# A change to a kernel

A Trainium2 kernel in raw Bass for eight cores. Each change is traced through the code before it is run; then its result is given, and at the end why.

## The inputs

From the reference program:

~~~python
kernel_name = 'mk_vit_tower_d1_tok_img768_r4_cf57db'
~~~

The reference program's inputs, by name, type and shape, before any split over the cores:

~~~text
x: float32 [32, 96, 96, 3]
L0_tok_W: float32 [768, 192]
L0_tok_b: float32 [192]
L0_tok_emb_table: float32 [38, 192]
L0_attn_w_qkv: float32 [576, 192]
L0_attn_w_proj: float32 [192, 192]
L0_attn_b_proj: float32 [192]
L0_ffn_ln1_g: float32 [192]
L0_ffn_ln1_b: float32 [192]
L0_ffn_in_proj_w: float32 [576, 192]
L0_ffn_in_proj_b: float32 [576]
L0_ffn_out_proj_w: float32 [192, 192]
L0_ffn_out_proj_b: float32 [192]
L0_ffn_ln2_g: float32 [192]
L0_ffn_ln2_b: float32 [192]
L0_ffn_router_w: float32 [8, 192]
L0_ffn_router_b: float32 [8]
L0_ffn_w1: float32 [8, 192, 768]
L0_ffn_b1: float32 [8, 768]
L0_ffn_w2: float32 [8, 768, 192]
L0_ffn_b2: float32 [8, 192]
~~~

## The kernel

This version passes the check below. Parts that the changes do not touch are left out, as marked.

~~~python
from contextlib import ExitStack
import numpy as np
import concourse.bass as bass
from concourse import mybir
F32 = mybir.dt.float32
ALU = mybir.AluOpType
ACT = mybir.ActivationFunctionType
AX = mybir.AxisListType
CORES, IMAGES, GRID, PATCH, D = 8, 32, 6, 16, 192
OWN = IMAGES // CORES
OTHERS = IMAGES - OWN
NPATCH = GRID * GRID
TOK = NPATCH + 1
S = TOK + 1
# ... lines 15 to 18 left out
KB = D // 2
OT = 2
PER = OWN // OT
OR = PER * S
XT = 8
XR = OTHERS * NPATCH // XT
# ... lines 25 to 30 stand in the diff
NU = H // HU
NG = NU // 2
R = HU * S
UW = 64
# ... lines 35 to 40 stand in the diff
SHIFT = 13.0 / ALPHA / BETA
STEP = 0.25 * ALPHA * BETA
GROUPS = 4
E, DFF = 8, 768
FC = DFF // 128
EU = E * FC
RING = 12
H_BANKS = 6
# ... lines 49 to 60 stand in the diff
BIG = 3.0e38
CHUNK_TILES = 2
CHUNK_IMAGES = CHUNK_TILES * XR // NPATCH
CHUNKS = [(0, OWN, 0, OT)] + [(OWN + i * CHUNK_IMAGES, CHUNK_IMAGES, OT + i * CHUNK_TILES, CHUNK_TILES)
# ... lines 65 to 69 left out
HALF_ROWS = [slice(0, 64), slice(64, 128)]
# ... lines 71 to 86 left out
C_HEAD = C_W + 1
# ... lines 88 to 92 left out
def build(nc, pat_own, pat_oth, w_tok, pos, b_tok, consts, wqk1, wv1, wproj1, bproj1, wqk2, bq2, bk2, wv2, bv2,
          wproj2, bproj2, affine, affine2, router, b_router, w1, w2, b1, b2, pick, out):
    with ExitStack() as ctx:
        embedding = ExitStack()
        scoring = ExitStack()
        def sb(name, shape, stack=ctx):
            return stack.enter_context(nc.sbuf_tensor(f"{name}_sb", shape, F32))
        def sem(name):
            return ctx.enter_context(nc.semaphore(name))
        def sems(name, n):
            return [sem(f"{name}{i}") for i in range(n)]
# ... lines 104 to 109 left out
        embedding.close()
        X = [sb(f"x_{s}", [128, NP, S]) for s in range(OWN)]
        V = [sb(f"v_{s}", [128, NP, S]) for s in range(OWN)]
# ... lines 113 to 120 stand in the diff
        kt = sb("kt", [128, NG, KEY_IMAGES, HALVES, S], scoring)
        xt = sb("xt", [KB, 2, COLS], scoring)
        ex = sb("ex", [R, UNITS, S], scoring)
        scoring_end = nc.sbuf_base
        scoring.close()
        w2t = sb("w2t", [128, E, FC * D])
        nt = sb("nt", [KB, OT, NG, OR])
# ... lines 128 to 131 left out
        xd = sb("xd", [OR, OT, KC, 2, 64])
        hacc = sb("hacc", [OR, OT, D])
        stat2 = sb("stat2", [OR, OT, 6])
        mv2 = sb("mv2", [OR, OT, 2])
        ve2, veu = sb("ve2", [OR, OT]), sb("veu", [OR, OT])
        rs2, rsu = sb("rs2", [OR, OT]), sb("rsu", [OR, OT])
# ... lines 138 to 146 stand in the diff
        top2 = sb("top2", [OR, OT, 8])
        lrep = sb("lrep", [OR, OT, 2 * E])
        chosen = sb("chosen", [OR, OT, E])
        pe8 = sb("pe8", [OR, OT, E])
        psel = sb("psel", [OR, OT, E])
        psum1 = sb("psum1", [OR, OT])
        pinv1 = sb("pinv1", [OR, OT])
        cmb = sb("cmb", [OR, OT, E])
        yt = sb("yt", [128, KC, OWN_COLS])
        outs = sb("outs", [OR, OT, D])
# ... lines 157 to 165 left out
        wcol = cst[0:R, C_W:C_W + 1]
        sel = [cst[0:R, C_SEL + SUM_ROWS - (b + 1) * HU:C_SEL + 2 * SUM_ROWS - (b + 1) * HU] for b in range(len(BATCHES))]
        head = [cst[:, C_HEAD + h:C_HEAD + h + 1] for h in range(HU)]
        minus_half = cst[:, C_HALF:C_HALF + 1]
# ... lines 170 to 183 stand in the diff
        br = sb("br", [OR, E])
        b1t = sb("b1t", [128, E, FC])
        b2t = sb("b2t", [128, D])
        pickt = sb("pickt", [128, E, 128])
# ... lines 188 to 207 left out
        ps = ctx.enter_context(nc.psum_tensor("ps", [128, 8, 512], F32))
        bank = [ps[:, i, :] for i in range(8)]
# ... lines 210 to 215 left out
        chain_bank = [bank[0:4], bank[4:8]]
# ... lines 217 to 219 left out
        spread_bank = [bank[2], bank[5], bank[6]]
        h_bank, y_bank, out_bank = [bank[i] for i in (0, 1, 3, 4, 2, 5)], bank[7], [bank[4], bank[0]]
# ... lines 222 to 225 left out
        out_done = sem("out_done")
        idle_ready = sem("idle_ready")
        pos_ready, zeroed, zeroed2, cls_done = sems("pos_ready", 2), sem("zeroed"), sem("zeroed2"), sem("cls_done")
        dve_step = sem("dve_step")
        var2_done, veps2_done, rstd2_done = sems("var2_done", OT), sems("veps2_done", OT), sems("rstd2_done", OT)
        vepsu_done, rstdu_done = sems("vepsu_done", OT), sems("rstdu_done", OT)
        var_done, veps_done, rstd_done = sem("var_done"), sem("veps_done"), sem("rstd_done")
        emb_ps, h_done, xn_done, xt_ps, xt_sb = sem("emb_ps"), sem("h_done"), sem("xn_done"), sem("xt_ps"), sem("xt_sb")
        qk_ps, qk_sb = sem("qk_ps"), sem("qk_sb")
        sc_ps, sub_done, exp_done, rz_done, en_done, cs_ps = (sem("sc_ps"), sem("sub_done"), sem("exp_done"), sem("rz_done"),
                                                              sem("en_done"), sem("cs_ps"))
        an_done, at_ps, at_sb, gram_ps, gram_sb = sem("an_done"), sem("at_ps"), sem("at_sb"), sem("gram_ps"), sem("gram_sb")
        v_ps, v_sb, u_ps, u_sb = sem("v_ps"), sem("v_sb"), sem("u_ps"), sem("u_sb")
        diag_done, spread_ps, cinv_done = sem("diag_done"), sem("spread_ps"), sem("cinv_done")
        x_done, half_ps, r_done, vw_done = (sems("x_done", OWN), sems("half_ps", OWN), sems("r_done", OWN),
                                            sems("vw_done", OWN))
        zeroed3 = sem("zeroed3")
        bias_ps, bias_sb = sem("bias_ps"), sem("bias_sb")
        nt_ps, nt_sb, proj_ps = sem("nt_ps"), sem("nt_sb"), sem("proj_ps")
        hown_b, h2_done, u_done, ub_done, xn2_done = sem("hown_b"), sem("h2_done"), sem("u_done"), sem("ub_done"), sem("xn2_done")
        x2_ps, x2_sb, qk2_ps, qk2_sb0, qk2_sb1 = sem("x2_ps"), sem("x2_sb"), sem("qk2_ps"), sem("qk2_sb0"), sem("qk2_sb1")
        v2_ps, v2_sb = sems("v2_ps", OT), sem("v2_sb")
        sc2_ps, sub2_done, exp2_done, an2_done = sem("sc2_ps"), sem("sub2_done"), sem("exp2_done"), sem("an2_done")
        at2_ps, at2_sb, ot_ps, ot_sb, mix_ps = (sem("at2_ps"), sem("at2_sb"), sem("ot_ps"),
                                                          sem("ot_sb"), sem("mix_ps"))
        xp_done, xm_n, xm_ps, xm_sb, router_ps, lsh_done, pe8_done = (sem("xp_done"), sem("xm_n"), sem("xm_ps"), sem("xm_sb"),
                                                                      sem("router_ps"), sem("lsh_done"), sem("pe8_done"))
# ... lines 253 to 262 stand in the diff
        class Steps:
            def __init__(self, eng, sem_):
                self.eng, self.sem, self.n = eng, sem_, 0
            def done(self, ins):
                self.n += 1
# ... lines 268 to 273 stand in the diff
            return ap.unsqueeze(2).to_broadcast([ap.shape[0], ap.shape[1], n])
        def pairs(b):
            return b[0:HP, 0:NP * S].rearrange("p (a n) -> p a n", n=S)
        def images_of(t):
            return range(t * PER, (t + 1) * PER)
        def unit_view(b, n, w=S):
            return b[0:R, 0:n * w].rearrange("p (a n) -> p a n", n=w)
# ... lines 281 to 287 left out
        LAG = 1
        SEQUENCE = []
        for k in range(2 * ITERS + LAG):
# ... lines 291 to 303 stand in the diff
                    chain(t, k)
        def run_experts(units, down, chain):
# ... lines 306 to 313 stand in the diff
                down(BLOCKS[-1])
        def run(order, steps):
            for step in order:
                steps[step[0]](int(step[1:]))
        @block.sync
        def _(sp):
            for piece in range(PIECES):
                ks = slice(piece * PC // PIECES, (piece + 1) * PC // PIECES)
                sp.dma_start(wtok[:, ks, :], w_tok[:, ks, :]).then_inc(tok_in[piece], 16)
                sp.dma_start(pt_own[:, 0, ks, :], pat_own[:, 0, ks, :]).then_inc(tok_in[piece], 16)
            sp.dma_start(pt_own[:, 1, :, :], pat_own[:, 1, :, :]).then_inc(patches_in[1], 16)
            sp.dma_start(posb[:, 0, :], pos[:, 0, :]).then_inc(pos_in[0], 16)
            sp.dma_start(btok[:, 0, :], b_tok[:, 0, :]).then_inc(pos_in[0], 16)
            for t in range(XT):
                sp.dma_start(pt_oth[:, t, :, :], pat_oth[t]).then_inc(patches_in[OT + t], 16)
                if t == 0:
                    sp.dma_start(cst[:, :], consts).then_inc(consts_in, 16)
                    sp.dma_start(posb[:, 1:3, :], pos[:, 1:3, :]).then_inc(pos_in[1], 16)
                    sp.dma_start(btok[:, 1:3, :], b_tok[:, 1:3, :]).then_inc(pos_in[1], 16)
                if t == 1:
                    for k, (lo, hi) in enumerate([(0, KB), (KB, D)]):
                        sp.dma_start(wqk[0][k][:, :, :], wqk1[lo:hi, :, :]).then_inc(qk1_in, 16)
            for k, (lo, hi) in enumerate([(0, KB), (KB, D)]):
                sp.dma_start(wv[0][k][:, :], wv1[lo:hi, :]).then_inc(attn1_in, 16)
            sp.dma_start(wproj[0][:, :, :], wproj1).then_inc(attn1_in, 16)
            sp.dma_start(bproj[0][:, :], bproj1).then_inc(attn1_in, 16)
            for k, (lo, hi) in enumerate([(0, KB), (KB, D)]):
                sp.dma_start(wqk[1][k][:, :, :], wqk2[lo:hi, :, :]).then_inc(attn2_in, 16)
                sp.dma_start(wv[1][k][:, :], wv2[lo:hi, :]).then_inc(attn2_in, 16)
            for dst, src in ((bq[:, :, :], bq2), (bk[:, :], bk2), (bv[:, :, :], bv2), (wproj[1][:, :, :], wproj2),
                             (bproj[1][:, :], bproj2), (aff[:, :], affine)):
                sp.dma_start(dst, src).then_inc(attn2_in, 16)
            for dst, src in ((aff2[:, :], affine2), (wr[:, :, :], router), (br[:, :], b_router),
                             (b1t[:, :, :], b1), (b2t[:, :], b2), (pickt[:, :, :], pick)):
                sp.dma_start(dst, src).then_inc(moe_in, 16)
            for e in range(E):
                sp.dma_start(w1t[:, e, :, :, :], w1[e]).then_inc(w1_in, 16)
            sp.wait_ge(cs_ps, len(BATCHES))
            for e in range(E):
                if e == 0:
                    for s in range(OWN):
                        sp.wait_ge(x_done[s], ITERS + 1)
                elif e % 2 == 0:
                    sp.wait_ge((h2_done, x2_ps, sc2_ps)[e // 2 - 1], OT)
# ... lines 358 to 365 stand in the diff
            mm = nc.tensor.matmul
            def tr(dst, src, n):
                return nc.tensor.transpose(dst, src, ident[0:n, 0:n])
            def keep_busy(free_bank, n):
                for _ in range(n):
                    mm(free_bank[:, 0:128], idle[:, 0:128], idle[:, 0:128], start=True, stop=True)
# ... lines 372 to 376 left out
            def embed(i):
# ... lines 378 to 382 left out
                for k in range(PC):
                    if i == 0 and k % (PC // PIECES) == 0:
                        pe.wait_ge(tok_in[k // (PC // PIECES)], 32)
                    src = pt_own[:, i, k, :] if i < OT else pt_oth[:, i - OT, k, :]
# ... lines 387 to 397 left out
            def qk(chunk):
# ... lines 399 to 404 left out
                for g in range(NG):
                    if chunk >= 1:
                        pe.wait_ge(qk_sb, (chunk - 1) * QK_PIECES + (g + 1) * GROUP_PIECES)
                    for kind in range(2):
                        dst = qk_bank[g][:, kind * width:(kind + 1) * width]
# ... lines 410 to 441 left out
            def own_v(half):
# ... lines 443 to 445 left out
                for i in range(PER):
                    s = half * PER + i
                    dst = qk_bank[half][0:S, i * D:(i + 1) * D]
                    tok = slice(s * S, (s + 1) * S)
# ... lines 450 to 452 left out
            def own_gram(s):
# ... lines 454 to 461 left out
                for h in range(H):
                    p, rows = h // 2, slice(h % 2 * 64, h % 2 * 64 + S)
                    last = mm(emb_bank[s % 2][rows, p * S:(p + 1) * S], at[:, s, h, :], at[:, s, h, :], start=True, stop=True)
                last.then_inc(gram_ps, 1)
            def own_u(i):
# ... lines 467 to 469 left out
                for h in range(H):
                    p, rows = h // 2, slice(h % 2 * 64, h % 2 * 64 + S)
# ... lines 472 to 484 left out
            def half_step(s, k):
                n = k // 2
                if k % 2 == 0:
                    pe.wait_ge(x_done[s], n + 1)
                    left, right = X[s], X[s]
                else:
                    pe.wait_ge(vw_done[s], 2 * (n + 1))
                    left, right = V[s], W[s]
                for h in range(H):
                    p, half, rows = h // 2, HALF_ROWS[h % 2], slice(h % 2 * 64, h % 2 * 64 + S)
# ... lines 495 to 509 stand in the diff
                C = chain_bank[t]
                tok = slice(t * OR, (t + 1) * OR)
                images = range(t * PER, (t + 1) * PER)
# ... lines 513 to 520 stand in the diff
                    for s in images:
                        pe.wait_ge(x_done[s], ITERS + 1)
                    for s in images:
                        for p in range(NP):
                            g, j = p // 3, p % 3
                            c = g * OR + s % PER * S
                            last = mm(C[0][j * 32:(j + 1) * 32, c:c + S], ubd[0:64 + S, s, p, :], X[s][0:64 + S, p, :], start=True, stop=True)
                    last.then_inc(nt_ps, 1)
                if k == 1:
                    pe.wait_ge(nt_sb, t + 1)
                    project(nt, 0, t, C[1][0:OR, 0:D]).then_inc(proj_ps, 1)
                if k == 3:
                    pe.wait_ge(xn2_done, t + 1)
                    features(t, C[0]).then_inc(x2_ps, 1)
                if k == 4:
# ... lines 536 to 538 left out
                    for g in range(NG):
                        if t == g == 0:
                            pe.wait_ge(bias_sb, 1)
                        for kind in range(2):
                            dst = C[2 + g][:, kind * OR:(kind + 1) * OR]
# ... lines 544 to 546 left out
                if k == 5:
                    for g, ready in enumerate((qk2_sb0, qk2_sb1)):
                        pe.wait_ge(ready, (HALVES + HU) * (t + 1))
# ... lines 550 to 559 left out
                if k == 6:
                    for s in images:
                        pe.wait_ge(an2_done, s + 1)
                        for i in range(NU):
                            last = tr(at2_bank(t, s)[0:TOK, i * R:(i + 1) * R], an[:, s, i, 0:TOK], R)
                        last.then_inc(at2_ps, 1)
# ... lines 566 to 582 stand in the diff
                    for c in range(KC):
                        last = tr(C[1][:, c * OR:(c + 1) * OR], xd[:, t, c, :, :].rearrange("p i n -> p (i n)"), OR)
                    last.then_inc(xm_ps, 1)
                if k == 10:
                    pe.wait_ge(xm_sb, KC * (t + 1))
# ... lines 588 to 603 stand in the diff
                for j in range(units.start, units.stop, 2):
                    e, f = j // FC, j % FC
                    if j == 0:
                        pe.wait_ge(w1_in, 16 * E)
                    if j == FIRST_BLOCK + 4:
                        pe.wait_ge(cb_sb0, 1)
                        pe.wait_ge(cb_sb1, 1)
                    elif j >= 4:
# ... lines 612 to 618 stand in the diff
            def down(units):
# ... lines 620 to 633 stand in the diff
            def inverse(t, k):
                for s in images_of(t):
                    half_step(s, k)
                if t == 0 and k < 2:
                    own_u(2 + k)
            def busy_chain(t, k):
                keep_busy(bank[3], FILL.get((t, k), 0))
                chain(t, k)
# ... lines 642 to 648 stand in the diff
                last.then_inc(yo_ps, 1)
        @block.scalar
        def _(act):
            def copy(dst, src, scale=1.0):
                return nc.scalar.activation(dst, src, ACT.Copy, scale=scale)
            def turned(i):
                act.wait_ge(xt_ps, i + 1)
                m = TILE_ROWS[i]
                copy(xt[:, :, cols(i)], tr_bank[0:KB, 0:256].rearrange("p (k n) -> p k n", k=2)[:, :, 0:m]).then_inc(xt_sb, 1)
            def qk(chunk):
# ... lines 659 to 666 left out
                for g in range(NG):
                    act.wait_ge(qk_ps, chunk * NG + g + 1)
                    keys, queries = [qk_bank[g][:, i * width:(i + 1) * width].rearrange("p (b n) -> p b n", b=n) for i in range(2)]
                    for half, rows in enumerate(HALF_ROWS):
                        place = key_image(first)
                        copy(kt[rows, g, place:place + n, half, toks[0]:toks[1]], keys[rows]).then_inc(qk_sb, 1)
                    for h in range(HU):
                        copy(qm[:, g, first:first + n, h, toks[0]:toks[1]], queries, head[h]).then_inc(qk_sb, 1)
# ... lines 675 to 686 left out
            def inverse(t, k):
# ... lines 688 to 698 left out
            def chain(t, k):
                C = chain_bank[t]
                tok = slice(t * OR, (t + 1) * OR)
                images = slice(t * PER, (t + 1) * PER)
                if k == 0:
                    act.wait_ge(nt_ps, t + 1)
                    copy(nt[:, t, :, :], C[0][0:KB, 0:NG * OR].rearrange("p (g n) -> p g n", g=NG)).then_inc(nt_sb, 1)
# ... lines 706 to 711 left out
                if k == 4:
# ... lines 713 to 719 left out
                    for h in range(HU):
                        nc.scalar.activation(qm2[:, 0, images, h, :], queries, ACT.Identity, bias=bq[:, 0, h:h + 1], scale=head[h])\
                            .then_inc(qk2_sb0, 1)
                if k == 5:
                    act.wait_ge(sub2_done, t + 1)
# ... lines 725 to 750 stand in the diff
                        spread_copy(copy, i).then_inc(cb_sb0, 1)
            def gelu(units):
                for j in units:
                    e, f = j // FC, j % FC
# ... lines 755 to 774 stand in the diff
            st = Steps(dve, dve_step)
            def front(i):
                m = TILE_ROWS[i]
# ... lines 778 to 784 left out
                VE.tensor_tensor(h, emb_bank[i % 2][0:m, 0:D], posb[0:m, pattern, :], ALU.add).then_inc(h_done, 1)
# ... lines 786 to 789 left out
            def back(i):
# ... lines 791 to 795 left out
                VE.tensor_scalar(xn[0:m, p, :], h, mv[0:m, p, 0:1], rstd[0:m, p:p + 1], ALU.subtract, ALU.mult).then_inc(xn_done, 1)
            def shift(b):
                n, u0 = BATCH_UNITS[b], UNIT0[b]
                src = unit_view(sc_bank[b % 2], n)
# ... lines 800 to 827 left out
            def own_u(i):
# ... lines 829 to 832 left out
                for h in range(2):
                    rows = slice(h * 64, h * 64 + S)
# ... lines 835 to 858 left out
            def inverse(t, k):
# ... lines 860 to 882 left out
            def chain(t, k):
                C = chain_bank[t]
                tok = slice(t * OR, (t + 1) * OR)
                images = slice(t * PER, (t + 1) * PER)
# ... lines 887 to 897 left out
                if k == 4:
# ... lines 899 to 903 left out
                    for half, rows in enumerate(HALF_ROWS):
                        VE.tensor_scalar(kt2[rows, 1, images, half, :], keys[rows], bk[rows, 1:2], None, ALU.add).then_inc(qk2_sb1, 1)
# ... lines 906 to 908 left out
                if k == 5:
                    dve.wait_ge(sc2_ps, t + 1)
                    src = pair_bank[t][0:R, :, 0:GROUPS * S].rearrange("p b (u n) -> p b u n", n=S)[:, :, :, 0:TOK]
# ... lines 912 to 914 left out
                    VE.tensor_tensor(ex2[:, t, :, :].rearrange("p (b u) n -> p b u n", b=2), src,
                                    most.unsqueeze(3).to_broadcast([R, 2, GROUPS, TOK]), ALU.subtract).then_inc(sub2_done, 1)
                if k == 6:
# ... lines 918 to 920 left out
                    st.done(VE.reciprocal(rz2[:, t, :], zs2[:, t, :]))
                    st.wait()
                    exps = ex2[:, t, :, :].rearrange("p (g s k) n -> p s g k n", g=NG, k=HALVES)
                    scale = rz2[:, t, :].rearrange("p (g s k) -> p s g k", g=NG, k=HALVES)
                    for i in range(PER):
# ... lines 926 to 939 stand in the diff
                    VE.tensor_tensor(xp[:, t, :], ub[:, t, :], C[0][0:OR, 0:D], ALU.add).then_inc(xp_done, 1)
                    moments(t, xp[:, t, :], xp_done, t + 1)
                if k == 9:
                    once = xp[:, t, :].rearrange("p (c n) -> p c n", c=KC)
                    normalize(t, xd[:, t, :, :, :], once.unsqueeze(2).to_broadcast([OR, KC, 2, 64]), rs2, rstd2_done[t], 2, xm_n)
# ... lines 945 to 970 stand in the diff
            def weigh(units):
                if units.start == 0:
                    dve.wait_ge(cb_sb0, 2)
                    dve.wait_ge(cb_sb1, 1)
                for j in units:
                    dve.wait_ge(gelu_done, j + 1)
                    VE.tensor_tensor(ht[:, j % RING, :], ht[:, j % RING, :], cb[:, j // FC, :], ALU.mult).then_inc(hc_done, 1)
# ... lines 978 to 981 left out
            for t in range(OT):
                dve.wait_ge(hacc_done, t + 1)
                dve.wait_ge(yo_ps, t + 1)
                VE.tensor_tensor(outs[:, t, :], hacc[:, t, :], out_bank[t][0:OR, 0:D], ALU.add).then_inc(outs_done, 1)
        @block.gpsimd
        def _(pool):
            G = nc.gpsimd
            def inv_sqrt(dst, ve, var, nth, var_done, veps_done, rstd_done, factor=None, eps=EPS):
                pool.wait_ge(var_done, nth)
                if factor:
                    G.tensor_scalar(ve, var, factor, eps, ALU.mult, ALU.add).then_inc(veps_done, 1)
                else:
                    G.tensor_scalar(ve, var, eps, None, ALU.add).then_inc(veps_done, 1)
                pool.wait_ge(veps_done, nth)
                G.tensor_tensor(dst, ve, minus_half[0:dst.shape[0], :], ALU.pow).then_inc(rstd_done, 1)
            def tile(i):
                m, p = TILE_ROWS[i], i % 2
                inv_sqrt(rstd[0:m, p:p + 1], veps[0:m, p:p + 1], mv[0:m, p, 1:2], i + 1, var_done, veps_done, rstd_done)
# ... lines 1000 to 1012 left out
            G.memset(ubd[:, :, :, :], 0.0).then_inc(zeroed3, 1)
            G.memset(cmbt[:, :], 0.0).then_inc(cmbt_zero, 1)
            pool.wait_ge(pos_in[0], 32)
            G.tensor_tensor(posb[:, 0, :], posb[:, 0, :], btok[:, 0, :], ALU.add).then_inc(pos_ready[0], 1)
# ... lines 1017 to 1020 left out
            G.tensor_tensor(posb[:, 1:3, :], posb[:, 1:3, :], btok[:, 1:3, :], ALU.add).then_inc(pos_ready[1], 1)
            run(POOL_ORDER, {"R": tile, "C": class_token, "N": softmax})
            pool.wait_ge(attn1_in, ATTN1_IN)
            for t in range(OT):
                pool.wait_ge(xn_done, t + 1)
                G.tensor_tensor(hown[:, t, :], hown[:, t, :], bproj[0][:, :], ALU.add).then_inc(hown_b, 1)
            def inverse(t, k):
# ... lines 1028 to 1032 left out
            def chain(t, k):
                if k == 1:
                    inv_sqrt(rs2[:, t:t + 1], ve2[:, t:t + 1], mv2[:, t, 1:2], 1, var2_done[t], veps2_done[t], rstd2_done[t],
                             1 + EPS, EPS * EPS)
                    inv_sqrt(rsu[:, t:t + 1], veu[:, t:t + 1], mv2[:, t, 1:2], 1, var2_done[t], vepsu_done[t], rstdu_done[t])
# ... lines 1038 to 1049 stand in the diff
def kernel(**inputs):
    import concourse.bacc as bacc
    from concourse.bass_utils import run_bass_kernel_spmd
    a = {k: np.asarray(v) for k, v in inputs.items()}
    f = np.float32
    x = a["x"].reshape(IMAGES, GRID, PATCH, GRID, PATCH, 3).transpose(0, 1, 3, 2, 4, 5).reshape(IMAGES, NPATCH, PD)
# ... lines 1056 to 1071 left out
    for half in range(2):
        consts[half * 64:half * 64 + S, C_SHIFT:C_SHIFT + S] = SHIFT * np.eye(S, dtype=f)
    for h in range(HU):
        rows = slice(h * S, (h + 1) * S)
# ... lines 1076 to 1078 left out
        for half in range(2):
# ... lines 1080 to 1082 left out
    UF = HU * DH
    def qk_columns(w):
        o = np.zeros((w.shape[1], 2 * NG, 128), f)
        for g in range(NG):
            for kind in range(2):
                for half in range(2):
                    r0 = (1 - kind) * D + (2 * g + half) * UF
                    o[:, 2 * g + kind, half * 64:half * 64 + UF] = w[r0:r0 + UF].T
        return o
    def qk_layout(w):
        return qk_columns(w)
    def v_dense(w):
# ... lines 1095 to 1108 stand in the diff
    bq2 = np.zeros((128, NG, HU), f)
    for g in range(NG):
        for h in range(HU):
# ... lines 1112 to 1120 stand in the diff
        for k in range(2):
            affine[:, 2 * k + n] = v1[k * KB:(k + 1) * KB]
        for c in range(KC):
            affine2[:, 2 * c + n] = np.tile(v2[c * 64:(c + 1) * 64], 2)
    b2 = np.zeros((128, D), f)
    b2[0:E] = a["L0_ffn_b2"]
    w1 = a["L0_ffn_w1"].reshape(E, KC, 64, FC // 2, 2, 128).transpose(0, 4, 2, 3, 1, 5).reshape(E, 128, FC // 2, KC, 128)
    shared = {
# ... lines 1129 to 1137 stand in the diff
    }
    shared = {k: np.ascontiguousarray(v) for k, v in shared.items()}
    in_maps = []
    for c in range(CORES):
        imgs = core_images(c)
        own = np.zeros((OWN, S, PD), f)
# ... lines 1144 to 1155 left out
~~~

## The check

Each version is built for the chip and then run in the instruction-level simulator with its race detector on. The run must end, and the outputs must be finite and agree with the reference within bounds. A version can fail by a data race, a semaphore race, a deadlock, NaN or inf, wrong values, a read of memory that it has not written, or a refusal by the build. The simulator fills memory that was never written with NaN and refuses most reads of bytes that still belong to an earlier tile.

## Change 1, to the kernel above

~~~diff
--- before.py
+++ after.py
@@ -25,6 +25,8 @@
 TILES = OT + XT
 TILE_ROWS = [OR] * OT + [XR] * XT
 OWN_COLS = OWN * S
+TR = PER * TOK
+MC = OWN * TOK
 COLS = OWN_COLS + OTHERS * NPATCH
 H, DH = 12, 16
 HU = 3
@@ -35,6 +37,7 @@
 UNITS = IMAGES * NU
 ITERS = 6
 NP = H // 2
+HG = H // 4
 HP = 128
 ALPHA = float(min(np.roots([1.0, 7.0, 15.0, 13.0]).real))
 BETA = 7.0 + ALPHA
@@ -49,12 +52,13 @@
 FIRST_BLOCK = 8
 BLOCKS = [range(0, FIRST_BLOCK)] + [range(j, min(j + H_BANKS, EU)) for j in range(FIRST_BLOCK, EU, H_BANKS)]
 KC = D // 64
+OUT_ROWS = [slice(0, 32), slice(32, TOK)]
 def hidden_bank(j):
     return j % 4 if j < FIRST_BLOCK else (j - FIRST_BLOCK) % H_BANKS
 SPREAD = 3
 WARM_UP = 7
-FILL = {(0, 3): 11, (0, 9): 8, (0, 11): 8}
-LATE = [(1, 11), (1, 12)]
+FILL = {(0, 3): 11, (0, 9): 8}
+LATE = [(0, 11), (1, 11), (1, 12)]
 EPS = 1e-5
 SCALE = DH ** -0.5
 ROOT = float(np.float32(np.sqrt(PADS)))
@@ -113,8 +117,8 @@
         W = [sb(f"w_{s}", [128, NP, S]) for s in range(OWN)]
         gall = [sb(f"gall_{s}", [128, NP, S]) for s in range(OWN)]
         at = sb("at", [S, OWN, H, S])
-        ht = sb("ht", [128, RING, OWN_COLS])
-        cb = sb("cb", [128, E, OWN_COLS])
+        ht = sb("ht", [128, RING, MC])
+        cb = sb("cb", [128, E, MC])
         if nc.sbuf_base < embedding_end:
             sb("embedding_rest", [128, (embedding_end - nc.sbuf_base) // 4])
         qm = sb("qm", [128, NG, IMAGES, HU, S], scoring)
@@ -138,9 +142,9 @@
         xn2 = sb("xn2", [OR, OT, D])
         x2 = [sb("x2a", [KB, OWN_COLS]), sb("x2b", [KB, OWN_COLS])]
         qm2 = sb("qm2", [128, NG, OWN, HU, S])
-        v2 = sb("v2", [S, OWN, NU * UW])
-        ot = sb("ot", [128, OT, NG, OR])
-        xm = sb("xm", [128, KC, OWN_COLS])
+        v2 = sb("v2", [S, OWN, D + DH])
+        ot = sb("ot", [128, OT, HG, OR])
+        xm = sb("xm", [128, KC, MC])
         lg = sb("lg", [OR, OT, 2 * E])
         lsh = sb("lsh", [OR, OT, E])
         top8 = sb("top8", [OR, OT, 8])
@@ -170,14 +174,14 @@
         stack = cst[:, C_STACK:C_STACK + 64]
         ones = cst[:, C_ONE:C_ONE + 128]
         w1t = sb("w1t", [128, E, FC // 2, KC, 128])
-        cmbt = sb("cmbt", [128, OWN_COLS])
+        cmbt = sb("cmbt", [128, MC])
         wqk = [[sb(f"wqk{l}{k}", [KB, 2 * NG, 128]) for k in range(2)] for l in range(2)]
-        wv = [[sb(f"wv{l}{k}", [KB, (D, NU * UW)[l]]) for k in range(2)] for l in range(2)]
-        wproj = [sb(f"wproj{l}", [(KB, 128)[l], NG, D]) for l in range(2)]
+        wv = [[sb(f"wv{l}{k}", [KB, D]) for k in range(2)] for l in range(2)]
+        wproj = [sb(f"wproj{l}", [(KB, 128)[l], (NG, HG)[l], D]) for l in range(2)]
         bproj = [sb(f"bproj{l}", [OR, D]) for l in range(2)]
         bq = sb("bq", [128, NG, HU])
         bk = sb("bk", [128, NG])
-        bv = sb("bv", [128, NG, OR])
+        bv = sb("bv", [128, HG, OR])
         aff = sb("aff", [KB, 4])
         aff2 = sb("aff2", [128, 2 * KC])
         wr = sb("wr", [64, KC, E])
@@ -253,10 +257,10 @@
         cmb_done, cmbt_ps, cmbt_sb, cb_ps, cb_sb0, cb_sb1 = (sem("cmb_done"), sem("cmbt_ps"), sem("cmbt_sb"), sem("cb_ps"),
                                                              sem("cb_sb0"), sem("cb_sb1"))
         h_ps, gelu_done, hc_done, down_done, yt_sb, yo_ps, outs_done = (
-            sem("h_ps"), sem("gelu_done"), sem("hc_done"), sem("down_done"), sem("yt_sb"), sem("yo_ps"),
+            sem("h_ps"), sem("gelu_done"), sem("hc_done"), sem("down_done"), sems("yt_sb", OT), sem("yo_ps"),
             sem("outs_done"))
         hacc_done = sem("hacc_done")
-        cmbt_zero, warm_done = sem("cmbt_zero"), sem("warm_done")
+        cmbt_zero, warm_done, v2_end, yt_zero = sem("cmbt_zero"), sem("warm_done"), sem("v2_end"), sem("yt_zero")
         block = ctx.enter_context(nc.Block())
         GROUP_PIECES = HALVES + HU
         QK_PIECES = NG * GROUP_PIECES
@@ -268,6 +272,10 @@
                 ins.then_inc(self.sem, 1)
             def wait(self):
                 self.eng.wait_ge(self.sem, self.n)
+        def tokens(ap):
+            return ap.rearrange("p (s n) -> p s n", n=S)[:, :, 0:TOK]
+        def token_cols(t):
+            return slice(t * TR, (t + 1) * TR)
         def cols(i):
             return slice(i * OR, (i + 1) * OR) if i < OT else slice(OWN_COLS + (i - OT) * XR, OWN_COLS + (i - OT + 1) * XR)
         def wide(ap, n):
@@ -291,13 +299,15 @@
             SEQUENCE += [("I", t, k - t * LAG) for t in range(OT) if 0 <= k - t * LAG < 2 * ITERS]
         for k in range(11):
             SEQUENCE += [("C", 0, k), ("C", 1, k)]
-        SEQUENCE += [("C", 0, 11)]
         def spread_copy(copy, i):
             n = min(SPREAD, E - i * SPREAD)
             return copy(cb[:, i * SPREAD:i * SPREAD + n, :],
-                        spread_bank[i][:, 0:n * OWN_COLS].rearrange("p (e n) -> p e n", e=n))
-        def run_sequence(inverse, chain, last=len(SEQUENCE)):
-            for kind, t, k in SEQUENCE[0:last]:
+                        spread_bank[i][:, 0:n * MC].rearrange("p (e n) -> p e n", e=n))
+        def out_features(copy, t):
+            return copy(yt[:, :, t * OR:(t + 1) * OR].rearrange("p c (s n) -> p c s n", n=S)[:, :, :, 0:TOK],
+                        y_bank[:, 0:KC * MC].rearrange("p (c s n) -> p c s n", c=KC, n=TOK)[:, :, t * PER:(t + 1) * PER, :])
+        def run_sequence(inverse, chain):
+            for kind, t, k in SEQUENCE:
                 if kind == "I":
                     inverse(t, k)
                 else:
@@ -306,8 +316,8 @@
             for n, block_units in enumerate(BLOCKS):
                 units(block_units)
                 if n == 0:
-                    chain(1, 11)
-                    chain(1, 12)
+                    for t, k in LATE:
+                        chain(t, k)
                 elif down:
                     down(BLOCKS[n - 1])
             if down:
@@ -358,8 +368,9 @@
                 sp.dma_start(w2t[:, e, :], w2[e]).then_inc(w2_in, 16)
             for t in range(OT):
                 sp.wait_ge(outs_done, t + 1)
-                sp.dma_start(out[t * PER, :, :], outs[0:TOK, t, :]).then_inc(out_done, 16)
-            sp.wait_ge(out_done, 16 * OWN)
+                for rows in OUT_ROWS:
+                    sp.dma_start(out[t * PER, rows, :], outs[rows, t, :]).then_inc(out_done, 16)
+            sp.wait_ge(out_done, 16 * OWN * len(OUT_ROWS))
         QK1_IN, ATTN1_IN, ATTN2_IN, MOE_IN = 16 * 2, 16 * 4, 16 * 10, 16 * 6
         @block.tensor
         def _(pe):
@@ -495,15 +506,16 @@
                     last = mm(inv_bank[s][rows, p * S:(p + 1) * S], left[half, p, :], right[half, p, :], start=True, stop=True)
                 last.then_inc(half_ps[s], 1)
             def project(src, l, t, dst):
-                for g in range(NG):
-                    last = mm(dst, src[:, t, g, :], wproj[l][:, g, :], start=(g == 0), stop=(g == NG - 1))
+                n = (NG, HG)[l]
+                for g in range(n):
+                    last = mm(dst, src[:, t, g, :], wproj[l][:, g, :], start=(g == 0), stop=(g == n - 1))
                 return last
             def features(t, dst):
                 tr(dst[0:KB, 0:OR], xn2[:, t, 0:KB], OR)
                 return tr(dst[0:KB, OR:2 * OR], xn2[:, t, KB:D], OR)
             def values2(t, i):
                 tok = slice((t * PER + i) * S, (t * PER + i + 1) * S)
-                dst = chain_bank[t][1][0:S, i * 256:(i + 1) * 256]
+                dst = chain_bank[t][1][0:S, i * D:(i + 1) * D]
                 mm(dst, x2[0][:, tok], wv[1][0][:, :], start=True, stop=False)
                 mm(dst, x2[1][:, tok], wv[1][1][:, :], start=False, stop=True).then_inc(v2_ps[t], 1)
             def chain(t, k):
@@ -513,8 +525,8 @@
                 if k == 0 and t == 0:
                     pe.wait_ge(u_sb, 2 * OWN)
                     pe.wait_ge(attn2_in, ATTN2_IN)
-                    for g in range(NG):
-                        last = mm(bank[2][0:OR, 0:D], bv[:, g, :], wproj[1][:, g, :], start=(g == 0), stop=(g == NG - 1))
+                    for g in range(HG):
+                        last = mm(bank[2][0:OR, 0:D], bv[:, g, :], wproj[1][:, g, :], start=(g == 0), stop=(g == HG - 1))
                     last.then_inc(bias_ps, 1)
                 if k == 0:
                     pe.wait_ge(u_sb, 2 * OWN)
@@ -566,17 +578,16 @@
                 if k == 7:
                     pe.wait_ge(v2_sb, t + 1)
                     pe.wait_ge(at2_sb, PER * (t + 1))
-                    for g in range(NG):
-                        for s in images:
-                            for half in range(2):
-                                i = 2 * g + half
-                                c = (g * PER + s % PER) * R
-                                last = mm(C[2][half * 64:half * 64 + 64, c:c + R],
-                                          v2[0:TOK, s, i * UW:(i + 1) * UW],
-                                          at[0:TOK, s, i * HU:(i + 1) * HU, :].rearrange("p h n -> p (h n)"), start=True, stop=True)
+                    if t == 0:
+                        pe.wait_ge(v2_end, 1)
+                    for s in images:
+                        for h in range(H):
+                            c = h // 4 * OR + s % PER * S
+                            last = mm(C[2][h % 4 * 32:(h % 4 + 1) * 32, c:c + S], v2[0:TOK, s, h * DH:h * DH + 32], at[0:TOK, s, h, :],
+                                      start=True, stop=True)
                     last.then_inc(ot_ps, 1)
                 if k == 8:
-                    pe.wait_ge(ot_sb, HU * (t + 1))
+                    pe.wait_ge(ot_sb, t + 1)
                     project(ot, 1, t, C[0][0:OR, 0:D]).then_inc(mix_ps, 1)
                 if k == 9:
                     pe.wait_ge(xm_n, t + 1)
@@ -588,16 +599,16 @@
                     if t == 0:
                         pe.wait_ge(moe_in, MOE_IN)
                     for c in range(KC):
-                        last = mm(C[2][0:OR, 0:E], xm[0:64, c, tok], wr[:, c, :], start=(c == 0), stop=(c == KC - 1))
+                        last = mm(C[2][0:TR, 0:E], xm[0:64, c, token_cols(t)], wr[:, c, :], start=(c == 0), stop=(c == KC - 1))
                     last.then_inc(router_ps, 1)
                 if k == 11:
                     pe.wait_ge(cmb_done, t + 1)
-                    tr(C[2][0:E, 0:OR], cmb[:, t, :], OR).then_inc(cmbt_ps, 1)
+                    tr(C[2][0:E, 0:TR], cmb[0:TR, t, :], TR).then_inc(cmbt_ps, 1)
                 if k == 12:
                     pe.wait_ge(cmbt_sb, OT)
                     for e in range(E):
-                        i = e % SPREAD * OWN_COLS
-                        last = mm(spread_bank[e // SPREAD][:, i:i + OWN_COLS], pickt[:, e, :], cmbt[:, :], start=True, stop=True)
+                        i = e % SPREAD * MC
+                        last = mm(spread_bank[e // SPREAD][:, i:i + MC], pickt[:, e, :], cmbt[:, :], start=True, stop=True)
                         if e % SPREAD == SPREAD - 1 or e == E - 1:
                             last.then_inc(cb_ps, 1)
             def hidden(units):
@@ -612,7 +623,7 @@
                         pe.wait_ge(gelu_done, j + 2 - (4 if j < FIRST_BLOCK + 4 else H_BANKS))
                     for c in range(KC):
                         for i, rows in enumerate(HALF_ROWS):
-                            last = mm(h_bank[hidden_bank(j + i)][:, 0:OWN_COLS], w1t[rows, e, f // 2, c, :], xm[rows, c, :],
+                            last = mm(h_bank[hidden_bank(j + i)][:, 0:MC], w1t[rows, e, f // 2, c, :], xm[rows, c, :],
                                       start=(c == 0), stop=(c == KC - 1))
                             if c == KC - 1:
                                 last.then_inc(h_ps, 1)
@@ -620,14 +631,14 @@
                 if units.start == 0:
                     pe.wait_ge(w2_in, 16 * E)
                     for c in range(KC):
-                        mm(y_bank[0:64, c * OWN_COLS:(c + 1) * OWN_COLS], b2t[:, c * 64:(c + 1) * 64], cmbt[:, :],
+                        mm(y_bank[0:64, c * MC:(c + 1) * MC], b2t[:, c * 64:(c + 1) * 64], cmbt[:, :],
                            start=(c == 0), stop=False)
                 for j in range(units.start, units.stop, 2):
                     pe.wait_ge(hc_done, j + 2)
                     for c in range(KC):
                         for i, rows in enumerate(HALF_ROWS):
                             e, f = (j + i) // FC, (j + i) % FC
-                            last = mm(y_bank[rows, c * OWN_COLS:(c + 1) * OWN_COLS], w2t[:, e, f * D + c * 64:f * D + (c + 1) * 64],
+                            last = mm(y_bank[rows, c * MC:(c + 1) * MC], w2t[:, e, f * D + c * 64:f * D + (c + 1) * 64],
                                       ht[:, (j + i) % RING, :], start=(j == 0 and i == 1 and c == 0), stop=(j + 2 == EU and c == KC - 1))
                             if c == KC - 1:
                                 last.then_inc(down_done, 1)
@@ -642,7 +653,7 @@
             run_sequence(inverse, busy_chain)
             run_experts(hidden, down, busy_chain)
             for t in range(OT):
-                pe.wait_ge(yt_sb, t + 1)
+                pe.wait_ge(yt_sb[t], 1)
                 tok = slice(t * OR, (t + 1) * OR)
                 for c in range(KC):
                     last = mm(out_bank[t][0:OR, c * 64:(c + 1) * 64], yt[:, c, tok], stack, start=True, stop=True)
@@ -725,26 +736,30 @@
                     nc.scalar.activation(ex2[:, t, :, :], ex2[:, t, :, :], ACT.Exp, scale=SCALE).then_inc(exp2_done, 1)
                 if k == 6:
                     act.wait_ge(v2_ps[t], PER)
-                    copy(v2[:, images, :], C[1][0:S, :].rearrange("p (s n) -> p s n", s=PER)).then_inc(v2_sb, 1)
+                    copy(v2[:, images, 0:D], C[1][0:S, 0:PER * D].rearrange("p (s n) -> p s n", s=PER)).then_inc(v2_sb, 1)
                     for i in range(PER):
                         act.wait_ge(at2_ps, PER * t + i + 1)
                         copy(at[0:TOK, t * PER + i, :, :], at2_bank(t, i)[0:TOK, 0:H * S].rearrange("p (h n) -> p h n", n=S))\
                             .then_inc(at2_sb, 1)
+                if k == 7:
+                    act.wait_ge(ot_ps, t + 1)
+                    copy(ot[:, t, :, :], C[2][:, 0:HG * OR].rearrange("p (g n) -> p g n", g=HG)).then_inc(ot_sb, 1)
                 if k == 9:
                     act.wait_ge(xm_ps, t + 1)
                     if t == 0:
                         act.wait_ge(moe_in, MOE_IN)
                     for c in range(KC):
-                        nc.scalar.activation(xm[:, c, tok], C[1][:, c * OR:(c + 1) * OR], ACT.Identity,
+                        nc.scalar.activation(xm[:, c, token_cols(t)].rearrange("p (s n) -> p s n", n=TOK),
+                                             tokens(C[1][:, c * OR:(c + 1) * OR]), ACT.Identity,
                                              bias=aff2[:, 2 * c + 1:2 * c + 2], scale=aff2[:, 2 * c:2 * c + 1]).then_inc(xm_sb, 1)
                 if k == 10:
                     act.wait_ge(lsh_done, t + 1)
-                    nc.scalar.activation(pe8[:, t, :], lsh[:, t, :], ACT.Exp).then_inc(pe8_done, 1)
+                    nc.scalar.activation(pe8[0:TR, t, :], lsh[0:TR, t, :], ACT.Exp).then_inc(pe8_done, 1)
                 if k == 11:
                     act.wait_ge(cmbt_ps, t + 1)
                     if t == 0:
                         act.wait_ge(cmbt_zero, 1)
-                    copy(cmbt[0:E, tok], C[2][0:E, 0:OR]).then_inc(cmbt_sb, 1)
+                    copy(cmbt[0:E, token_cols(t)], C[2][0:E, 0:TR]).then_inc(cmbt_sb, 1)
                 if k == 12:
                     for i in range(0, -(-E // SPREAD), 2):
                         act.wait_ge(cb_ps, i + 1)
@@ -755,20 +770,20 @@
                     act.wait_ge(h_ps, j + 1)
                     if j >= RING:
                         act.wait_ge(down_done, j - RING + 1)
-                    nc.scalar.activation(ht[:, j % RING, :], h_bank[hidden_bank(j)][:, 0:OWN_COLS], ACT.Gelu, bias=b1t[:, e, f:f + 1])\
+                    nc.scalar.activation(ht[:, j % RING, :], h_bank[hidden_bank(j)][:, 0:MC], ACT.Gelu, bias=b1t[:, e, f:f + 1])\
                         .then_inc(gelu_done, 1)
-            run_sequence(inverse, chain, len(SEQUENCE) - 1)
+            run_sequence(inverse, chain)
             nc.scalar.activation(warm[:, :], idle[0:1, 0:1], ACT.Gelu).then_inc(warm_done, 1)
             act.wait_ge(warm_done, 1)
-            chain(0, 11)
             run_experts(gelu, None, chain)
             act.wait_ge(down_done, EU)
+            act.wait_ge(yt_zero, 1)
             for t in range(OT):
-                tok = slice(t * OR, (t + 1) * OR)
-                copy(yt[:, :, tok], y_bank[:, 0:KC * OWN_COLS].rearrange("p (c n) -> p c n", c=KC)[:, :, tok]).then_inc(yt_sb, 1)
+                out_features(copy, t).then_inc(yt_sb[t], 1)
             for t in range(OT):
                 act.wait_ge(outs_done, t + 1)
-                nc.scalar.dma_start(out[t * PER + 1, :, :], outs[S:S + TOK, t, :]).then_inc(out_done, 16)
+                for rows in OUT_ROWS:
+                    nc.scalar.dma_start(out[t * PER + 1, rows, :], outs[S + rows.start:S + rows.stop, t, :]).then_inc(out_done, 16)
         @block.vector
         def _(dve):
             VE = nc.vector
@@ -926,14 +941,6 @@
                         dst = an[:, t * PER + i, :, 0:TOK].rearrange("p (g k) n -> p g k n", g=NG)
                         VE.tensor_tensor(dst, exps[:, i], scale[:, i].unsqueeze(3).to_broadcast([R, NG, HALVES, TOK]), ALU.mult)\
                             .then_inc(an2_done, 1)
-                if k == 7:
-                    dve.wait_ge(ot_ps, t + 1)
-                    src = C[2][:, 0:NG * PER * R].rearrange("p (s h n) -> p s h n", h=HU, n=S)
-                    dst = ot[:, t, :, :].rearrange("p g (s n) -> p (g s) n", n=S)
-                    VE.tensor_scalar(dst, src[:, :, 0, :], head[0], None, ALU.mult).then_inc(ot_sb, 1)
-                    for h in range(1, HU):
-                        dve.wait_ge(ot_sb, HU * t + h)
-                        VE.scalar_tensor_tensor(dst, src[:, :, h, :], head[h], dst, ALU.mult, ALU.add).then_inc(ot_sb, 1)
                 if k == 8:
                     dve.wait_ge(ub_done, t + 1)
                     dve.wait_ge(mix_ps, t + 1)
@@ -945,26 +952,26 @@
                 if k == 10:
                     dve.wait_ge(moe_in, MOE_IN)
                     dve.wait_ge(router_ps, t + 1)
-                    st.done(VE.tensor_tensor(lg[:, t, 0:E], C[2][0:OR, 0:E], br[:, :], ALU.add))
+                    st.done(VE.tensor_tensor(lg[0:TR, t, 0:E], C[2][0:TR, 0:E], br[0:TR, :], ALU.add))
                     st.wait()
-                    st.done(VE.max(top8[:, t, :], lg[:, t, 0:E]))
+                    st.done(VE.max(top8[0:TR, t, :], lg[0:TR, t, 0:E]))
                     st.wait()
-                    VE.tensor_scalar(lsh[:, t, :], lg[:, t, 0:E], top8[:, t, 0:1], None, ALU.subtract).then_inc(lsh_done, 1)
-                    st.done(VE.tensor_copy(top2[:, t, 0:2], top8[:, t, 0:2]))
+                    VE.tensor_scalar(lsh[0:TR, t, :], lg[0:TR, t, 0:E], top8[0:TR, t, 0:1], None, ALU.subtract).then_inc(lsh_done, 1)
+                    st.done(VE.tensor_copy(top2[0:TR, t, 0:2], top8[0:TR, t, 0:2]))
                     st.wait()
-                    st.done(VE.match_replace(lrep[:, t, :], top2[:, t, :], lg[:, t, :], BIG))
+                    st.done(VE.match_replace(lrep[0:TR, t, :], top2[0:TR, t, :], lg[0:TR, t, :], BIG))
                     st.wait()
-                    st.done(VE.tensor_tensor(chosen[:, t, :], lrep[:, t, 0:E], lg[:, t, 0:E], ALU.not_equal))
+                    st.done(VE.tensor_tensor(chosen[0:TR, t, :], lrep[0:TR, t, 0:E], lg[0:TR, t, 0:E], ALU.not_equal))
                 if k == 11:
                     dve.wait_ge(pe8_done, t + 1)
                     st.wait()
-                    st.done(VE.tensor_tensor(psel[:, t, :], pe8[:, t, :], chosen[:, t, :], ALU.mult))
+                    st.done(VE.tensor_tensor(psel[0:TR, t, :], pe8[0:TR, t, :], chosen[0:TR, t, :], ALU.mult))
                     st.wait()
-                    st.done(VE.tensor_reduce(psum1[:, t:t + 1], psel[:, t, :], axis=AX.X, op=ALU.add))
+                    st.done(VE.tensor_reduce(psum1[0:TR, t:t + 1], psel[0:TR, t, :], axis=AX.X, op=ALU.add))
                     st.wait()
-                    st.done(VE.reciprocal(pinv1[:, t:t + 1], psum1[:, t:t + 1]))
+                    st.done(VE.reciprocal(pinv1[0:TR, t:t + 1], psum1[0:TR, t:t + 1]))
                     st.wait()
-                    VE.tensor_scalar(cmb[:, t, :], psel[:, t, :], pinv1[:, t:t + 1], None, ALU.mult).then_inc(cmb_done, 1)
+                    VE.tensor_scalar(cmb[0:TR, t, :], psel[0:TR, t, :], pinv1[0:TR, t:t + 1], None, ALU.mult).then_inc(cmb_done, 1)
                 if k == 12:
                     dve.wait_ge(cb_ps, 2)
                     spread_copy(VE.tensor_copy, 1).then_inc(cb_sb1, 1)
@@ -1038,12 +1045,16 @@
                 if k == 8:
                     inv_sqrt(rs2[:, t:t + 1], ve2[:, t:t + 1], mv2[:, t, 1:2], 2, var2_done[t], veps2_done[t], rstd2_done[t])
                 if k == 2:
+                    if t == 0:
+                        G.memset(v2[:, :, D:D + DH], 0.0).then_inc(v2_end, 1)
                     pool.wait_ge(bias_sb, 1)
                     pool.wait_ge(u_done, t + 1)
                     G.tensor_tensor(ub[:, t, :], u[:, t, :], bproj[1][:, :], ALU.add).then_inc(ub_done, 1)
                 if k == 8:
                     pool.wait_ge(xp_done, t + 1)
                     G.tensor_tensor(hacc[:, t, :], h2[:, t, :], xp[:, t, :], ALU.add).then_inc(hacc_done, 1)
+                    if t == OT - 1:
+                        G.memset(yt[:, :, :].rearrange("p c (s n) -> p c s n", n=S)[:, :, :, S - 1], 0.0).then_inc(yt_zero, 1)
             run_sequence(inverse, chain)
 def core_images(c):
     return [(c * OWN + i) % IMAGES for i in range(IMAGES)]
@@ -1095,14 +1106,10 @@
         return w[2 * D:].T
     def proj_dense(w):
         return w.T.reshape(NG, KB, D).transpose(1, 0, 2)
-    def v_layout(w):
-        o = np.zeros((w.shape[1], NU, UW), f)
-        o[:, :, 0:UF] = w[2 * D:].T.reshape(w.shape[1], NU, UF)
-        return o.reshape(w.shape[1], NU * UW)
-    def proj_layout(w):
-        o = np.zeros((2, 64, NG, D), f)
-        o[:, 0:UF] = w.T.reshape(NG, 2, UF, D).transpose(1, 2, 0, 3)
-        return o.reshape(128, NG, D)
+    def by_head(rows):
+        o = np.zeros((4, 32, HG, rows.shape[1]), f)
+        o[:, 0:DH] = rows.reshape(HG, 4, DH, rows.shape[1]).transpose(1, 2, 0, 3)
+        return o.reshape(128, HG, rows.shape[1])
     wq, wi, bi = a["L0_attn_w_qkv"], a["L0_ffn_in_proj_w"], a["L0_ffn_in_proj_b"]
     b2d = qk_layout(bi.reshape(3 * D, 1))[0]
     bk2 = np.stack([b2d[2 * g] for g in range(NG)], axis=1)
@@ -1112,9 +1119,6 @@
             for half in range(2):
                 rows = slice(half * 64 + h * DH, half * 64 + (h + 1) * DH)
                 bq2[rows, g, h] = b2d[2 * g + 1][rows]
-    bv2 = np.zeros((2, 64, NG), f)
-    bv2[:, 0:UF] = bi[2 * D:].reshape(NG, 2, UF).transpose(1, 2, 0)
-    bv2 = bv2.reshape(128, NG)
     affine, affine2 = np.zeros((KB, 4), f), np.zeros((128, 2 * KC), f)
     for n, name in enumerate(("g", "b")):
         v1, v2 = a["L0_ffn_ln1_" + name], a["L0_ffn_ln2_" + name]
@@ -1129,9 +1133,9 @@
         "w_tok": a["L0_tok_W"].reshape(PC, 128, D).transpose(1, 0, 2), "pos": pos, "b_tok": b_tok, "consts": consts,
         "wqk1": qk_layout(wq), "wv1": v_dense(wq), "wproj1": proj_dense(a["L0_attn_w_proj"]),
         "bproj1": np.tile(a["L0_attn_b_proj"], (OR, 1)),
-        "wqk2": qk_layout(wi), "bq2": bq2, "bk2": bk2, "wv2": v_layout(wi),
-        "bv2": np.repeat(bv2[:, :, None], OR, axis=2),
-        "wproj2": proj_layout(a["L0_ffn_out_proj_w"]), "bproj2": np.tile(a["L0_ffn_out_proj_b"], (OR, 1)), "affine": affine,
+        "wqk2": qk_layout(wi), "bq2": bq2, "bk2": bk2, "wv2": v_dense(wi),
+        "bv2": by_head(np.tile(bi[2 * D:, None], (1, OR))),
+        "wproj2": by_head(a["L0_ffn_out_proj_w"].T), "bproj2": np.tile(a["L0_ffn_out_proj_b"], (OR, 1)), "affine": affine,
         "affine2": affine2, "router": a["L0_ffn_router_w"].T.reshape(KC, 64, E).transpose(1, 0, 2), "b_router": np.tile(a["L0_ffn_router_b"], (OR, 1)),
         "w1": w1, "w2": a["L0_ffn_w2"].reshape(E, FC, 128, D).transpose(0, 2, 1, 3).reshape(E, 128, FC * D),
         "b1": a["L0_ffn_b1"].reshape(E, FC, 128).transpose(2, 0, 1), "b2": b2, "pick": pick,
~~~

### Trace

1. Hunks in order.
- Constants TR=74, MC=148, HG=3, OUT_ROWS; FILL loses (0,11); LATE gains it.
- ht, cb, xm, cmbt go from 152 to 148 columns. v2 becomes [38,4,208], ot [128,2,3,76], wv[1] [96,192], wproj[1] [128,3,192], bv [128,3,76].
- yt_sb becomes two semaphores; v2_end and yt_zero are new.
- Helpers tokens, token_cols, out_features. SEQUENCE loses ("C",0,11); run_experts loops over LATE.
- SP and ACT split the out stores; out_done target 16·4·2.
- PE: project, values2, bias, k=7, k=8, k=10, k=11, k=12, hidden, down, final wait.
- ACT: k=6, a new k=7, k=9 to 11, gelu, tail. DVE: k=7 removed, k=10 and k=11 narrowed to TR rows. Pool: two memsets. Host: by_head, v_dense for wv2.

2. Order after moving (0,11). PE runs SEQUENCE to k=10, then hidden(0..7), (0,11), (1,11), (1,12). ACT runs SEQUENCE, warm, gelu(0..7), then the same three. Hidden j=0,2 need no gelu wait; j=4 needs gelu_done>=2 and j=6 needs >=4, and ACT gives both from h_ps. ACT at (0,11) then waits cmbt_ps>=1, which PE gives after cmb_done>=1. No cycle between these two.

3. Does DVE still run chain(0,11)? Its driver (lines 978 to 981) is left out. Weigh(0) waits cb_sb0>=2, so DVE cannot use the units-then-chain order of run_experts even in the passing code. LATE existed as [(1,11),(1,12)] while the old run_experts wrote those two calls out literally, so its reader is in code not printed. The printed lines show no omission. This stays the one open dependence.

4. Banks once hidden block 0 precedes (0,11). It writes banks 0,1,3,4. Bank 0 and bank 4 were last read by the DVE add into xp; PE's k=9 wait on xm_n covers both t. Bank 1 was read by ACT for xm; PE at k=10 waits xm_sb>=3(t+1), 6 at t=1. Bank 3's chain uses are earlier. (0,11) writes bank 2, whose router result DVE read before cmb_done. (1,11) writes bank 6, likewise. k=12 writes banks 2,5,6 after cmbt_sb>=2. Bank 5 was released by xm_sb. j=12 enters bank 2 and bank 5 behind cb_sb0>=1 and cb_sb1>=1. The lost cmb_done wait ahead of hidden protected none of these banks.

5. PE k=7. For h=0, s=0: partitions 0:32, columns 0:38. For h=5, s=1: partitions 32:64, c=76+38=114. For h=11, s=1: partitions 96:128, c=152+38=190, to 228. The 24 matmuls cover 128 partitions × 228 columns, exactly what ACT copies. Each has start=True and no later accumulation, and the Trainium skill (PSUM) says first_mm clears bits and not data, so neighbours survive. K=37, M=32 with output starts 0/32/64/96 matches the column tile positions; all operands start on row 0, so no two row tiles share the bank.

6. Which v2 bytes does h=11 read? Columns 176:208. ACT writes 0:192; the Pool memset writes D:D+DH=192:208. PE at t=0 waits v2_end>=1 and its queue order carries that to t=1. Pool issues the memset in (0,2), after waits on var2_done in k=1, so PE is not stranded. The extra 16 columns of other heads produce finite rows 16..31 in each quadrant, and by_head leaves the matching wproj rows zero.

7. Does the v2 memset hit live scoring data, since v2 is allocated after scoring.close()? Pool has passed var2_done[0], which follows proj_ps, which follows nt_ps, which follows x_done[s]>=ITERS+1. All score work is upstream of that.

8. Weight layout. by_head reshapes to (3,4,16,n) and transposes to (4,16,3,n): partition 32q+d, group g holds head 4g+q. PE uses quadrant h%4, group h//4. Same mapping. bv by the same function gives [128,3,76]. v_dense gives columns h·16+d, read at h*DH. wv2 rows 0:96 and 96:192 match [KB,D]. ATTN2_IN still counts ten DMAs.

9. values2: i=0 fills 0:192, i=1 192:384 of C[1], each pair complete before the next start. ACT waits v2_ps[t]>=2 and copies 0:384 into v2[:, images, 0:192]. Shapes agree.

10. ot moves from DVE to ACT: one increment per t, PE waits ot_sb>=t+1. The removed block's waits were ot_ps (now on ACT) and internal ot_sb steps. DVE k=8 relies on mix_ps, which is behind ot_sb. C[2] is rewritten at k=10 after that wait.

11. Compact columns. ACT k=9 reads [128,2,37] out of 76 and writes 74 columns at 74t. The router gives 74 rows, cmb rows use the same order, cmbt columns 0:74 and 74:148 match. All 148 columns of xm are written before hidden. DVE rows 74,75 of lg are no longer written, and every read is cut to 0:TR. The upper half of lg and the rest of top2 must be filled in lines not shown, whose tiles do not change here.

12. Spread: 3·148=444 columns in a bank; e=7 sits in bank 6 at 148:296, n=2 for i=2. y_bank uses 444. The bias start on c=0 clears partitions 0:64, and j=0,i=1,c=0 starts 64:128; other columns find clear bits and overwrite, then accumulate.

13. yt. ACT writes [128,3,2,37] per t, source columns c·148+(2t+s)·37+n. PE reads all 76 columns per t, so columns 37 and 75 matter: Pool zeroes index 37 of every image. Is that seen by PE? ACT waits yt_zero>=1 before incrementing yt_sb[t], and PE waits on that. Pool issues it at (1,8) after xp_done>=2, no cycle.

14. Stores: rows 0:32 and 32:37; on ACT partitions 38:70 and 70:75. Eight DMAs × 16 = 128 = 16·4·2. Only the final total is waited, so sharing the semaphore is harmless.

15. Space. wproj +768, bv +304, wv −512, cmbt −16; v2 −768, ot +608, xm −48; ht and cb −320, refilled by embedding_rest if short. Growth is at most about 544 B per partition; the total cannot be formed. Semaphores grow by three from roughly 140.

16. Weighing: no fault follows from the printed lines. The riskiest new access is the h=11 read of v2 columns 192:208, closed by `pe.wait_ge(v2_end, 1)`. What remains is the unprinted DVE driver and the small growth in space. The forecast is that the version passes.

Verdict before the run: it passes the check (chance of passing: 86 in 100).

### Result

The version passed the check. It also gave the right result on a Trainium2 chip.

## Why change 1 passed

A near version read memory that it had not written, or went out of bounds:

~~~text
RuntimeError: Attempt to read data for sbuf tensor yt_sb (id: 67) accessed memory that's potentially conflicting with
  - ex_sb (line 103, 
~~~

From that version to this one:

~~~diff
--- before.py
+++ after.py
@@ -258,8 +258,8 @@
                                                              sem("cb_sb0"), sem("cb_sb1"))
         h_ps, gelu_done, hc_done, down_done, yt_sb, yo_ps, outs_done = (
-            sem("h_ps"), sem("gelu_done"), sem("hc_done"), sem("down_done"), sem("yt_sb"), sem("yo_ps"),
+            sem("h_ps"), sem("gelu_done"), sem("hc_done"), sem("down_done"), sems("yt_sb", OT), sem("yo_ps"),
             sem("outs_done"))
         hacc_done = sem("hacc_done")
-        cmbt_zero, warm_done, v2_end = sem("cmbt_zero"), sem("warm_done"), sem("v2_end")
+        cmbt_zero, warm_done, v2_end, yt_zero = sem("cmbt_zero"), sem("warm_done"), sem("v2_end"), sem("yt_zero")
         block = ctx.enter_context(nc.Block())
         GROUP_PIECES = HALVES + HU
@@ -304,4 +304,7 @@
             return copy(cb[:, i * SPREAD:i * SPREAD + n, :],
                         spread_bank[i][:, 0:n * MC].rearrange("p (e n) -> p e n", e=n))
+        def out_features(copy, t):
+            return copy(yt[:, :, t * OR:(t + 1) * OR].rearrange("p c (s n) -> p c s n", n=S)[:, :, :, 0:TOK],
+                        y_bank[:, 0:KC * MC].rearrange("p (c s n) -> p c s n", c=KC, n=TOK)[:, :, t * PER:(t + 1) * PER, :])
         def run_sequence(inverse, chain):
             for kind, t, k in SEQUENCE:
@@ -651,5 +654,5 @@
             run_experts(hidden, down, busy_chain)
             for t in range(OT):
-                pe.wait_ge(yt_sb, t + 1)
+                pe.wait_ge(yt_sb[t], 1)
                 tok = slice(t * OR, (t + 1) * OR)
                 for c in range(KC):
@@ -775,9 +778,7 @@
             run_experts(gelu, None, chain)
             act.wait_ge(down_done, EU)
+            act.wait_ge(yt_zero, 1)
             for t in range(OT):
-                tok = slice(t * OR, (t + 1) * OR)
-                copy(yt[:, :, tok].rearrange("p c (s n) -> p c s n", n=S)[:, :, :, 0:TOK],
-                     y_bank[:, 0:KC * MC].rearrange("p (c s n) -> p c s n", c=KC, n=TOK)[:, :, images_of(t).start:images_of(t).stop, :])\
-                    .then_inc(yt_sb, 1)
+                out_features(copy, t).then_inc(yt_sb[t], 1)
             for t in range(OT):
                 act.wait_ge(outs_done, t + 1)
@@ -1053,4 +1054,6 @@
                     pool.wait_ge(xp_done, t + 1)
                     G.tensor_tensor(hacc[:, t, :], h2[:, t, :], xp[:, t, :], ALU.add).then_inc(hacc_done, 1)
+                    if t == OT - 1:
+                        G.memset(yt[:, :, :].rearrange("p c (s n) -> p c s n", n=S)[:, :, :, S - 1], 0.0).then_inc(yt_zero, 1)
             run_sequence(inverse, chain)
 def core_images(c):
~~~

The place most easily broken is `yt`. ACT used to copy all 76 columns of each `t`. `out_features` now copies only `[:, :, :, 0:TOK]`, 37 of 38 columns per image, while PE still reads `yt[:, c, tok]`, all 76. Local columns 37 and 75 therefore need another writer. Pool supplies it with `G.memset(yt[:, :, :]...[:, :, :, S - 1], 0.0).then_inc(yt_zero, 1)`. ACT runs `act.wait_ge(yt_zero, 1)` before its copies increment `yt_sb[t]`, and PE waits `yt_sb[t]`, so both writers precede the read.

The near version had the same narrowed copy but neither the memset nor the wait. Its message names a read of `yt_sb` bytes potentially conflicting with `ex_sb`, scoring data. The pad columns are the bytes that nothing had rewritten. The deciding rule, that the simulator refuses most reads of bytes that still belong to an earlier tile, comes from the check and the message. The helper and the split of `yt_sb` do not by themselves write those columns.

The similar overread in `v2` is covered too: head 11 reads columns 176:208, ACT writes 0:192, and the memset of `D:D + DH` writes 192:208 before `pe.wait_ge(v2_end, 1)` passes.

The trace in hindsight. The forecast was right. Step 13 decided it: it asked who writes columns 37 and 75 and closed the question with the memset and the chain `yt_zero` to `yt_sb[t]`. The near run confirms that this was the real risk. Step 16 ranked the `v2` columns as riskiest; that access is equally real, but no run shows it failing. Step 3 left the DVE driver open and step 15 the space total; the passing build and run settle both for this version. Step 7 rests on left-out lines for the link from `proj_ps` to `var2_done`, step 11 on left-out fills of `lg` and `top2`, and step 15's "roughly 140" semaphores is a guess.

To carry over. When a copy is narrowed to skip pad columns in a buffer laid over earlier data, compare it with the width each consumer still reads, and find the writer of the difference and the wait that orders it before the read.
